# Layer-0 message sums: deeper buffering, one-hot widening shared by GpSimd and ScalarE, sums added straight into X, and batched layer-norm statistics

A Trainium2 kernel in raw Bass, reviewed for correctness before it was run.

## The reference

~~~python
import numpy as np
import jax
import jax.numpy as jnp
def _softmax(x, axis=-1):
    return jax.nn.softmax(x, axis=axis)
def _gelu(x):
    return jax.nn.gelu(x, approximate=True)
def _silu(x):
    return jax.nn.silu(x)
def _sigmoid(x):
    return jax.nn.sigmoid(x)
def _layernorm(x, axis=-1, eps=1e-05):
    m = jnp.mean(x, axis=axis, keepdims=True)
    v = jnp.var(x, axis=axis, keepdims=True)
    return (x - m) / jnp.sqrt(v + eps)
def _scatter_add(tgt, idx, src, axis=0):
    return tgt.at[idx].add(src)
def _segment_sum(src, seg, n):
    return jax.ops.segment_sum(src, seg, n)
kernel_name = 'mk_gnn_resnorm_d2_gnn_r8_074746'
def setup_inputs(seed: int=0):
    np.random.seed(seed)
    _w = jnp.asarray
    def _rec_inputs():
        import jax
        import jax.numpy as jnp
        _gk = jax.random.key(seed)
        x = -0.0006008 + 1.001 * jax.random.normal(jax.random.fold_in(_gk, 1), (6250, 128), jnp.float32)
        src = jax.random.randint(jax.random.fold_in(_gk, 2), (200000,), 0, 6250, jnp.int32)
        dst = jax.random.randint(jax.random.fold_in(_gk, 3), (200000,), 0, 6250, jnp.int32)
        _o = jnp.argsort(dst, stable=True)
        src = src[_o]
        dst = dst[_o]
        return (x, src, dst)
    x, src, dst = _rec_inputs()
    def _L0_gnn_setup():
        import jax, jax.numpy as jnp
        import numpy as np
        N_NODES = 2500
        N_EDGES = 80000
        CHANNEL = 128
        LEAKY_ALPHA = 0.2
        key = jax.random.key(seed)
        k_h, k_w, k_a, k_s, k_d = jax.random.split(key, 5)
        C = CHANNEL
        h = jax.random.normal(k_h, (N_NODES, C), dtype=jnp.float32)
        w = jax.random.normal(k_w, (2 * C, C), dtype=jnp.float32) * np.sqrt(2.0 / (3 * C))
        a = jax.random.normal(k_a, (C, 1), dtype=jnp.float32) * np.sqrt(2.0 / (C + 1))
        src = jax.random.randint(k_s, (N_EDGES,), 0, N_NODES, dtype=jnp.int32)
        dst = jax.random.randint(k_d, (N_EDGES,), 0, N_NODES, dtype=jnp.int32)
        return {'h': h, 'w': w, 'a': a, 'src': src, 'dst': dst}
    _L0_gnn_all = _L0_gnn_setup()
    _L0_gnn_in = {k: v for k, v in _L0_gnn_all.items() if k in ('w', 'a')}
    del _L0_gnn_all
    def _L1_gnn_setup():
        import jax, jax.numpy as jnp
        import numpy as np
        N = 12500
        E = 200000
        IN_DIM = 128
        HEADS = 4
        OUT_DIM = 32
        ALPHA = 0.2
        EPS = 1e-08
        key = jax.random.key(seed)
        k1, k2, k3, k4, k5, k6 = jax.random.split(key, 6)
        x = jax.random.normal(k1, (N, IN_DIM), dtype=jnp.float32)
        edge_index = jax.random.randint(k2, (2, E), 0, N, dtype=jnp.int64)
        W = jax.random.normal(k3, (IN_DIM, HEADS * OUT_DIM), dtype=jnp.float32) * (2.0 / IN_DIM) ** 0.5
        A_left = jax.random.normal(k4, (HEADS, OUT_DIM, 1), dtype=jnp.float32) * (2.0 / OUT_DIM) ** 0.5
        A_right = jax.random.normal(k5, (HEADS, OUT_DIM, 1), dtype=jnp.float32) * (2.0 / OUT_DIM) ** 0.5
        residual_projection = jax.random.normal(k6, (IN_DIM, HEADS * OUT_DIM), dtype=jnp.float32) * (2.0 / IN_DIM) ** 0.5
        return {'x': x, 'edge_index': edge_index, 'W': W, 'A_left': A_left, 'A_right': A_right, 'residual_projection': residual_projection}
    _L1_gnn_all = _L1_gnn_setup()
    _L1_gnn_in = {k: v for k, v in _L1_gnn_all.items() if k in ('W', 'A_left', 'A_right', 'residual_projection')}
    del _L1_gnn_all
    return {'x': x, 'src': src, 'dst': dst, 'L0_gnn_w': _L0_gnn_in['w'], 'L0_gnn_a': _L0_gnn_in['a'], 'L1_gnn_W': _L1_gnn_in['W'], 'L1_gnn_A_left': _L1_gnn_in['A_left'], 'L1_gnn_A_right': _L1_gnn_in['A_right'], 'L1_gnn_residual_projection': _L1_gnn_in['residual_projection']}
def reference(x, src, dst, L0_gnn_w, L0_gnn_a, L1_gnn_W, L1_gnn_A_left, L1_gnn_A_right, L1_gnn_residual_projection):
    import jax
    import jax.numpy as jnp
    def _L0_gnn_ref(h, w, a, src, dst):
        import jax, jax.numpy as jnp
        import numpy as np
        N_NODES = 2500
        N_EDGES = 80000
        CHANNEL = 128
        LEAKY_ALPHA = 0.2
        N = h.shape[0]
        hi = h[src]
        hj = h[dst]
        hij = jnp.concatenate([hi, hj], axis=-1)
        e = jnp.matmul(jax.nn.leaky_relu(jnp.matmul(hij, w), LEAKY_ALPHA), a)
        exp_e = jnp.exp(e)
        denom = jax.ops.segment_sum(exp_e, src, num_segments=N)
        att = exp_e / denom[src]
        out = jax.ops.segment_sum(hi * att, dst, num_segments=N)
        return out
    def _L1_gnn_ref(x, edge_index, W, A_left, A_right, residual_projection):
        import jax, jax.numpy as jnp
        import numpy as np
        N = 12500
        E = 200000
        IN_DIM = 128
        HEADS = 4
        OUT_DIM = 32
        ALPHA = 0.2
        EPS = 1e-08
        n = x.shape[0]
        H = jnp.matmul(x, W).reshape(n, HEADS, OUT_DIM).transpose(1, 0, 2)
        H_s = jnp.einsum('hnd,hd->hn', H, A_left[..., 0])
        H_t = jnp.einsum('hnd,hd->hn', H, A_right[..., 0])
        src = edge_index[0]
        tgt = edge_index[1]
        s = H_s[:, src] + H_t[:, tgt]
        s = jnp.where(s >= 0, s, ALPHA * s)
        s = jnp.exp(s - jnp.max(s))
        denom = jnp.zeros((HEADS, n), dtype=s.dtype).at[:, src].add(s)
        alpha = s / (denom[:, src] + EPS)
        H_sf = H[:, tgt]
        agg = jnp.zeros((HEADS, n, OUT_DIM), dtype=H.dtype).at[:, src].add(alpha[..., None] * H_sf)
        agg = agg + jnp.matmul(x, residual_projection).reshape(n, HEADS, OUT_DIM).transpose(1, 0, 2)
        res = agg.transpose(1, 0, 2).reshape(n, HEADS * OUT_DIM)
        return jax.nn.elu(res)
    edge_index = jnp.stack([src, dst])
    x = _layernorm(x + _L0_gnn_ref(x, L0_gnn_w, L0_gnn_a, src, dst), axis=-1)
    x = _layernorm(x + _L1_gnn_ref(x, edge_index, L1_gnn_W, L1_gnn_A_left, L1_gnn_A_right, L1_gnn_residual_projection), axis=-1)
    return x
_drawn_inputs = setup_inputs
def setup_inputs(seed=0):
    import zlib
    import numpy as np
    out = dict(_drawn_inputs(seed))
    spreads = {}
    factors = {}
    for name, (base, spread) in spreads.items():
        noise = np.random.default_rng([zlib.crc32(name.encode()), seed]).standard_normal(out[name].shape)
        drawn = base * np.exp(spread * noise) if base else spread * noise
        out[name] = jnp.asarray(drawn.astype(out[name].dtype))
    for name, factor in factors.items():
        out[name] = (out[name] * factor).astype(out[name].dtype)
    return out
~~~

## The kernel before

This version passed the check below.

Parts that the change does not touch are left out, as marked.

~~~python
from contextlib import ExitStack
import concourse.bass as bass
from concourse import mybir
F32 = mybir.dt.float32
BF16 = mybir.dt.bfloat16
I32 = mybir.dt.int32
U32 = mybir.dt.uint32
ALU = mybir.AluOpType
ACT = mybir.ActivationFunctionType
AX = mybir.AxisListType
RMAX = bass.bass_isa.ReduceOp.max
P = 128
C = 128
HEADS = 4
D = C // HEADS
ALPHA = 0.2
LN_EPS = 1e-5
SM_EPS = 1e-8
NEVER = -1e30
LIMIT = 80.0
ENGINES = mybir.ALL_ENGINES
EP = 125
CZ = C + 2
W_T = 36
WIN = P * W_T
STEP, SAMPLED = 100, 80
class Stage(ExitStack):
# ... lines 28 to 30 left out
    def semaphore(self, name):
        self.semaphores.append(self.nc.alloc_semaphore(name))
# ... lines 33 to 55 left out
NBK = 49
PAIRS = 25
SCORE_COLS = 32
GX = 7
LOADS_1, AHEAD_1 = 3, 5
R_BYTES = 4 * P
CHUNK = 7
FIRST_WINDOWS = 2
# ... lines 64 to 78 left out
def bin_windows(nc, k, PQ, rows, wide_rows, src_rows, X, x, src, dst, e0):
    NB, RING, E = NBK, 3, dst.shape[0]
    LANE_G, BLK_G, SUB_B, SUB_T, SPREADS = 8, 7, 7, 6, 4
    HALF, LATE = W_T // 2, 8
    EARLY = W_T - LATE
    SAME, FIRST, SECOND = 37 * W_T, FIRST_WINDOWS, 4
    F32R = mybir.dt.float32r
    with Stage(nc) as ctx:
        def sb(name, shape, dt=F32):
            return ctx.enter_context(nc.sbuf_tensor(f"bin_{name}", shape, dt))
        def ps(name, shape, dt=F32):
            return ctx.enter_context(nc.psum_tensor(f"bin_{name}", shape, dt))
        s = {n: ctx.semaphore("bin_" + n) for n in (
# ... lines 92 to 95 left out
        read = [ctx.semaphore(f"bin_read{h}") for h in range(2)]
        second_read = ctx.semaphore("bin_second_read")
# ... lines 98 to 409 left out
def score_edges(nc, k, PQ, rows, e0, den_out, flag, edges):
    NB, PER = NBK, 13
    R = PAIRS * PER
    HOTS, EARLY, RING, LANES = 3, 3, 4, 3
# ... lines 414 to 421 left out
    with Stage(nc) as ctx:
        def sb(name, shape, dt=F32):
            return ctx.enter_context(nc.sbuf_tensor(f"sc_{name}", shape, dt))
        def ps(name, shape, dt=F32):
            return ctx.enter_context(nc.psum_tensor(f"sc_{name}", shape, dt))
        s = {n: ctx.semaphore("sc_" + n) for n in (
# ... lines 428 to 430 left out
        last_loaded = ctx.semaphore("sc_last_loaded")
# ... lines 432 to 468 left out
        DEN = 14
# ... lines 470 to 485 left out
        LAST = slots(PAIRS - 1)[1][-1] + 1
        with nc.Block() as block:
# ... lines 488 to 503 left out
            def _(dve):
                ch = Chain(dve, s["chain"])
                def make(r):
# ... lines 507 to 511 left out
                    nc.vector.tensor_scalar(hot[:, r % HOTS, 0:early, :, 0:nw, :], bytes_of(r)[:, 0:early, :, 0:nw, :],
                                            k.part1[:, 0:1], None, ALU.is_equal).then_inc(s["hot"], 1)
                def leaky(r):
                    pair, step, b0, w, nw = of(r)
# ... lines 516 to 518 left out
                    nc.vector.scalar_tensor_tensor(out=y, in0=z, scalar=ALPHA, in1=y, op0=ALU.mult, op1=ALU.add
                                                   ).then_inc(s["leaky"], 1)
                def take_rest(pair):
                    n0, nw = 2 * pair, (2 if pair < PAIRS - 1 else 1)
                    dve.wait_ge(s["part_high"], pair + 1)
                    if pair >= 1:
                        dve.wait_ge(s["part_middle"], pair)
                        dve.wait_ge(s["parts"], pair)
                    nc.vector.tensor_tensor(rest[:, 0:nw], e0[:, n0:n0 + nw, 0:NB], ep[:, pair % 2, 0:nw, :, 0], ALU.subtract
                                            ).then_inc(s["part_rest"], 1)
                def take_low(pair):
                    nw = 2 if pair < PAIRS - 1 else 1
                    dve.wait_ge(s["part_middle"], pair + 1)
                    nc.vector.tensor_tensor(ep[:, pair % 2, 0:nw, :, 2], rest[:, 0:nw], ep[:, pair % 2, 0:nw, :, 1], ALU.subtract
                                            ).then_inc(s["parts"], 1)
                def lane_hot(pair, i):
                    c = pair * DEN + i
                    o, b0 = den_items(pair)[i]
                    if c >= LANES:
                        dve.wait_ge(s["added"], c - LANES + 1)
                    if i == 0:
                        dve.wait_ge(s["staged"], pair + 1)
                    compare_lanes(nc, k, ohs[:, c % LANES], lane_pairs[:, pair % 2, o, b0:b0 + GX, :]).then_inc(s["lane_hot"], 1)
                nc.vector.memset(zeros[:], 0.0)
                ch.link(nc.vector.memset(spread[:], 0.0))
# ... lines 544 to 583 left out
            def _(pe):
                def gather(r):
                    pair, step, b0, w, nw = of(r)
                    pe.wait_ge(s["hot"], r + 1)
                    if r >= 2:
                        pe.wait_ge(s["leaky"], r - 1)
# ... lines 590 to 621 left out
                def add(pair, i):
# ... lines 623 to 627 left out
                    for b in range(GX):
                        at = 3 * (b0 + b)
                        ins = nc.tensor.matmul(nps[:, at:at + 3], ohs[:, c % LANES, b, :], ep[:, pair % 2, o, b0 + b, :],
                                               start=False, stop=False, skip_group_check=True)
                    ins.then_inc(s["added"], 1)
                pe.wait_ge(s["const"], 1)
                for r in range(LAST + 1):
                    if r < R:
                        gather(r)
                    if r == 12:
                        pe.wait_ge(s["counted"], 2)
                        nc.tensor.matmul(cps, k.ones[:], count[:, 0:1], start=True, stop=False)
                        nc.tensor.matmul(cps, k.ones[:], count[:, 1:2], start=False, stop=True).then_inc(s["count_summed"], 1)
                    if r == 18:
                        pe.wait_ge(s["flagged"], 1)
                        nc.tensor.matmul(nps[:, 0:3 * NB], k.ident_b[:], zeros[:], start=True, stop=False).then_inc(s["opened"], 1)
                    pair, step = divmod(r - 2, PER)
                    if 2 <= r < R + 2 and (step % 2 == 1 or step == PER - 1):
# ... lines 646 to 648 left out
                    for pair in due("turn", r):
                        turn(pair)
                nc.tensor.matmul(nps[:, 0:3 * NB], k.ident_b[:], zeros[:], start=False, stop=True).then_inc(s["closed"], 1)
            @block.scalar
            def _(act):
                def make(r):
                    pair, step, b0, w, nw = of(r)
                    c = late_steps(r)
# ... lines 657 to 690 left out
                def take_high(pair):
                    n0, nw = 2 * pair, (2 if pair < PAIRS - 1 else 1)
                    act.wait_ge(s["exp"], pair + 1)
                    if pair >= 2:
                        act.wait_ge(s["added"], (pair - 1) * DEN)
                    nc.scalar.copy(ep[:, pair % 2, 0:nw, :, 0], e0[:, n0:n0 + nw, 0:NB]).then_inc(s["part_high"], 1)
                def take_middle(pair):
                    nw = 2 if pair < PAIRS - 1 else 1
                    act.wait_ge(s["part_rest"], pair + 1)
                    nc.scalar.copy(ep[:, pair % 2, 0:nw, :, 1], rest[:, 0:nw]).then_inc(s["part_middle"], 1)
                def stage(pair):
                    if pair >= 2:
                        act.wait_ge(s["lane_hot"], (pair - 1) * DEN)
                    nw = 2 if pair < PAIRS - 1 else 1
                    nc.scalar.copy(lane_pairs[:, pair % 2, 0:nw], k.SL[:, 0, 2 * pair:2 * pair + nw, 0:NB].unsqueeze(3)
                                   .to_broadcast([P, nw, NB, 2])).then_inc(s["staged"], 1)
                act.wait_ge(s["const"], 1)
                make(0)
                for r in range(LAST):
# ... lines 710 to 721 left out
                    for pair in due("middle", r):
                        take_middle(pair)
def compare_lanes(nc, k, out, lanes):
    pairs = [P, GX, P // 2, 2]
    return nc.vector.tensor_tensor(out.rearrange("p i (u v) -> p i u v", v=2),
                                   k.iota_b[:].rearrange("p (u v) -> p u v", v=2).unsqueeze(1).to_broadcast(pairs),
                                   lanes.unsqueeze(2).to_broadcast(pairs), ALU.is_equal)
def layer0_sums(nc, k, parts, xs, den, src_rows, e0, X, S, mean_var):
    NB, PER = NBK, NBK // GX
    R = NB * PER
    RING, LOADS, SPLIT = 3, 4, 4
    BY_SCALAR = (2, 4, 6)
    F32R = mybir.dt.float32r
    with Stage(nc) as ctx:
        def sb(name, shape, dt=F32):
            return ctx.enter_context(nc.sbuf_tensor(f"l0_{name}", shape, dt))
        def ps(name, shape, dt=F32):
            return ctx.enter_context(nc.psum_tensor(f"l0_{name}", shape, dt))
        s = {n: ctx.semaphore("l0_" + n) for n in (
            "chain", "scaled", "scaled_late", "part_high", "part_rest", "part_middle", "part_low",
            "hot", "staged", "lane", "lane_wide", "gathered", "messages", "late_messages", "high", "low", "added", "taken", "summed", "stats")}
        loaded = [ctx.semaphore(f"l0_loaded{h}") for h in range(LOADS)]
        rden = sb("rden", [P, k.NI])
        got = sb("got", [P, LOADS, GX * P], BF16)
        hot = sb("src_onehot", [P, RING, GX, P], BF16)
        lane, lane_wide = sb("lane", [P, 2, GX, P], BF16), sb("lane_wide", [P, 2, GX, P], F32R)
        lane_pairs = sb("lane_pairs", [P, 2, NB, 2], BF16)
        msg, halves = sb("messages", [P, 2, GX, C]), sb("message_halves", [P, 2, SPLIT, 2, C], F32R)
        stats = sb("stats", [P, 2, 6])
        gps = ps("gathered", [P, 2, 1024])
        acc = ps("acc", [P, 2, 512])
        def chunk(c):
# ... lines 754 to 760 left out
        with nc.Block() as block:
            @block.sync
            def _(sp):
                for u in range(R):
                    n, g = divmod(u, PER)
                    if u >= LOADS:
                        sp.wait_ge(s["hot"], u - LOADS + 1)
                    sp.dma_start(got[:, u % LOADS], src_rows[n, g * GX:(g + 1) * GX].rearrange("b l -> (b l)").partition_broadcast(P)
                                 ).then_inc(loaded[u % LOADS], 16)
            @block.vector
            def _(dve):
# ... lines 772 to 775 left out
                def part_rest(c):
                    wait_scaled(dve, c)
                    dve.wait_ge(s["part_high"], c + 1)
                    nc.vector.tensor_tensor(xs[:, chunk(c), :], xs[:, chunk(c), :], parts[:, chunk(c), 0, :], ALU.subtract
                                            ).then_inc(s["part_rest"], 1)
                def part_low(c):
                    dve.wait_ge(s["part_middle"], c + 1)
                    nc.vector.tensor_tensor(parts[:, chunk(c), 2, :], xs[:, chunk(c), :], parts[:, chunk(c), 1, :], ALU.subtract
                                            ).then_inc(s["part_low"], 1)
                def make(u):
                    dve.wait_ge(loaded[u % LOADS], 16 * (u // LOADS + 1))
                    if u >= RING:
                        dve.wait_ge(s["gathered"], u - RING + 1)
                    nc.vector.tensor_scalar(hot[:, u % RING].rearrange("p i l -> p (i l)"), got[:, u % LOADS], k.part1[:, 0:1],
                                            None, ALU.is_equal).then_inc(s["hot"], 1)
                def weigh(t):
                    n, g = divmod(t, PER)
                    dve.wait_ge(s["gathered"], t + 1)
                    if t >= 2:
                        dve.wait_ge(s["low"], t - 1)
                    nc.vector.tensor_tensor(msg[:, t % 2, 0:SPLIT], gps[:, t % 2, 0:SPLIT * P].rearrange("p (i c) -> p i c", i=SPLIT),
                                            e0[:, n, g * GX:g * GX + SPLIT].unsqueeze(2).to_broadcast([P, SPLIT, C]), ALU.mult
                                            ).then_inc(s["messages"], 1)
                def take_low(t):
                    dve.wait_ge(s["high"], t + 1)
                    nc.vector.tensor_tensor(halves[:, t % 2, :, 1, :], msg[:, t % 2, 0:SPLIT], halves[:, t % 2, :, 0, :], ALU.subtract
                                            ).then_inc(s["low"], 1)
                def take(n):
                    dve.wait_ge(s["added"], (n + 1) * PER)
                    nc.vector.tensor_reduce(S[:, n, :], acc[:, n % 2, 0:2 * C].rearrange("p (q c) -> p c q", q=2), AX.X, ALU.add
                                            ).then_inc(s["taken"], 1)
                def measure(n):
                    dve.wait_ge(s["summed"], n + 1)
                    nc.vector.bn_stats(stats[:, n % 2, :], X[:, n, :]).then_inc(s["stats"], 1)
                def average(n):
                    dve.wait_ge(s["stats"], n + 1)
                    nc.vector.bn_aggr(mean_var[:, n, :], stats[:, n % 2, :])
                def find_lanes(t):
                    n, g = divmod(t, PER)
                    if t >= 2:
                        dve.wait_ge(s["lane_wide"], t - 1)
                    if g == 0:
                        dve.wait_ge(s["staged"], n + 1)
                    compare_lanes(nc, k, lane[:, t % 2], lane_pairs[:, n % 2, g * GX:(g + 1) * GX, :]).then_inc(s["lane"], 1)
                ch.link(nc.vector.tensor_scalar(den, den, 1.1754944e-38, None, ALU.max))
                ch.link(nc.vector.reciprocal(rden[:], den))
                scale(0)
                scale(1)
                part_rest(0)
                for t in range(-2, R):
                    c = t + 3
                    if c + 1 < PER and c + 1 not in BY_SCALAR:
                        scale(c + 1)
                    if c < PER:
                        part_rest(c)
                    if c - 1 < PER:
                        part_low(c - 1)
                    if t + 2 < R:
                        make(t + 2)
                    if t >= 0:
                        weigh(t)
                    if 0 <= t + 1 < R:
                        find_lanes(t + 1)
                    if t >= 0:
                        take_low(t)
                    if t >= PER and t % PER == 2:
                        take(t // PER - 1)
                    if t >= PER and t % PER == 4:
                        measure(t // PER - 1)
                    if t >= PER and t % PER == 5:
                        average(t // PER - 1)
                take(NB - 1)
                measure(NB - 1)
                average(NB - 1)
            @block.gpsimd
            def _(pool):
                for n in range(NB):
                    pool.wait_ge(s["taken"], n + 1)
                    nc.gpsimd.tensor_tensor(X[:, n, :], X[:, n, :], S[:, n, :], ALU.add).then_inc(s["summed"], 1)
            @block.tensor
            def _(pe):
                def gather(t):
                    n, g = divmod(t, PER)
                    pe.wait_ge(s["hot"], t + 1)
                    if n == 0:
                        pe.wait_ge(s["part_low"], g + 1)
                    if t >= 2:
                        pe.wait_ge(s["messages"], t - 1)
                        pe.wait_ge(s["late_messages"], t - 1)
                    for i in range(GX):
                        for q in range(3):
                            ins = nc.tensor.matmul(gps[:, t % 2, i * P:(i + 1) * P], hot[:, t % RING, i, :],
                                                   parts[:, g * GX + i, q, :], start=(q == 0), stop=(q == 2))
                    ins.then_inc(s["gathered"], 1)
                def add_up(t):
                    n, g = divmod(t, PER)
                    pe.wait_ge(s["late_messages"], t + 1)
                    pe.wait_ge(s["lane_wide"], t + 1)
                    if g == 0 and n >= 2:
                        pe.wait_ge(s["taken"], n - 1)
                    for i in range(SPLIT, GX):
                        nc.tensor.matmul(acc[:, n % 2, 0:C], lane_wide[:, t % 2, i, :].bitcast(F32), msg[:, t % 2, i, :],
                                         start=(g == 0 and i == SPLIT), stop=False, skip_group_check=True)
                    pe.wait_ge(s["low"], t + 1)
                    for i in range(SPLIT):
                        last = g == PER - 1 and i == SPLIT - 1
                        ins = nc.tensor.matmul(acc[:, n % 2, 0:2 * C], lane_wide[:, t % 2, i, :],
                                               halves[:, t % 2, i].rearrange("p h c -> p (h c)"), start=False, stop=last,
                                               skip_group_check=True)
                    ins.then_inc(s["added"], 1)
                for t in range(-1, R):
                    if t + 1 < R:
                        gather(t + 1)
                    if t >= 0:
                        add_up(t)
            @block.scalar
            def _(act):
                def scale(c):
                    for b in range(c * GX, (c + 1) * GX):
                        ins = nc.scalar.activation(xs[:, b, :], X[:, b, :], ACT.Copy, scale=rden[:, b:b + 1])
                    ins.then_inc(s["scaled_late"], 1)
                def part_high(c):
                    wait_scaled(act, c)
                    nc.scalar.copy(parts[:, chunk(c), 0, :], xs[:, chunk(c), :]).then_inc(s["part_high"], 1)
                def part_middle(c):
                    act.wait_ge(s["part_rest"], c + 1)
                    nc.scalar.copy(parts[:, chunk(c), 1, :], xs[:, chunk(c), :]).then_inc(s["part_middle"], 1)
                def widen(t):
                    act.wait_ge(s["lane"], t + 1)
                    if t >= 2:
                        act.wait_ge(s["added"], t - 1)
                    nc.scalar.copy(lane_wide[:, t % 2], lane[:, t % 2]).then_inc(s["lane_wide"], 1)
                def weigh_late(t):
                    n, g = divmod(t, PER)
                    act.wait_ge(s["gathered"], t + 1)
                    if t >= 2:
                        act.wait_ge(s["added"], t - 1)
                    for i in range(SPLIT, GX):
                        b = g * GX + i
                        ins = nc.scalar.activation(msg[:, t % 2, i, :], gps[:, t % 2, i * P:(i + 1) * P], ACT.Copy,
                                                   scale=e0[:, n, b:b + 1])
                    ins.then_inc(s["late_messages"], 1)
                def take_high(t):
                    act.wait_ge(s["messages"], t + 1)
                    nc.scalar.copy(halves[:, t % 2, :, 0, :], msg[:, t % 2, 0:SPLIT]).then_inc(s["high"], 1)
                def stage(n):
                    if n >= 2:
                        act.wait_ge(s["lane"], (n - 1) * PER)
                    nc.scalar.copy(lane_pairs[:, n % 2], k.SL[:, 1, n, 0:NB].unsqueeze(2).to_broadcast([P, NB, 2])
                                   ).then_inc(s["staged"], 1)
                stage(0)
                act.wait_ge(s["chain"], 2)
# ... lines 928 to 930 left out
                part_middle(0)
                part_high(2)
                part_middle(1)
                widen(0)
                for t in range(R):
                    c = t + 3
                    if c < PER:
                        if c in BY_SCALAR:
                            scale(c)
                        part_high(c)
                    if c - 1 < PER:
                        part_middle(c - 1)
                    weigh_late(t)
                    take_high(t)
                    if t + 1 < R:
                        widen(t + 1)
                    if t % PER == 3 and t // PER + 1 < NB:
                        stage(t // PER + 1)
def rows_ahead(S):
# ... lines 950 to 962 left out
def norm_and_project(nc, k, X, mean_var, hp, R, got, S, wide_rows):
    NB, PER = NBK, 3
    HW, W = C + 2 * HEADS, 2 * C + 2 * HEADS
    G = -(-NB // PER)
    with Stage(nc) as ctx:
        def sb(name, shape, dt=F32):
            return ctx.enter_context(nc.sbuf_tensor(f"np_{name}", shape, dt))
        def ps(name, shape):
            return ctx.enter_context(nc.psum_tensor(f"np_{name}", shape, F32))
        s = {n: ctx.semaphore("np_" + n) for n in (
# ... lines 973 to 982 left out
        with nc.Block() as block:
# ... lines 984 to 988 left out
            def _(dve):
                ch = Chain(dve, s["chain"])
                def norm(g):
                    for b in range(g * PER, g * PER + count(g)):
                        ins = nc.vector.tensor_scalar(X[:, b, :], X[:, b, :], mean_var[:, b, 0:1], rstd[:, b:b + 1], ALU.subtract, ALU.mult)
                    ins.then_inc(s["normed"], 1)
                def take_rest(g):
                    dve.wait_ge(s["high"], g + 1)
                    if g >= 2:
                        dve.wait_ge(s["low"], g - 1)
                    nc.vector.tensor_tensor(rest[:, g % 2, 0:count(g), :], product(g), hp[:, blocks(g), 0, :], ALU.subtract
                                            ).then_inc(s["rest"], 1)
                def take_low(g):
                    dve.wait_ge(s["middle"], g + 1)
                    nc.vector.tensor_tensor(hp[:, blocks(g), 2, :], rest[:, g % 2, 0:count(g), :], hp[:, blocks(g), 1, :],
                                            ALU.subtract).then_inc(s["low"], 1)
                ch.link(nc.vector.tensor_scalar(dev[:], mean_var[:, :, 1], LN_EPS, None, ALU.add))
                nc.vector.memset(R[:, NB:, :], 0.0)
# ... lines 1007 to 1042 left out
            def _(act):
# ... lines 1044 to 1049 left out
                def take_high(g):
                    act.wait_ge(s["product"], g + 1)
                    nc.scalar.copy(hp[:, blocks(g), 0, :], product(g)).then_inc(s["high"], 1)
                def keep(g):
                    nc.scalar.copy(R[:, blocks(g), :], rps[:, g % 2, 0:count(g) * C].rearrange("p (i c) -> p i c", c=C)
# ... lines 1055 to 1067 left out
def layer1(nc, k, hp, got, wide_rows, spare, X, S, den4):
    NB, PER, AHEAD = NBK, NBK // GX, 9
    R = NB * PER
    RING = AHEAD + 2
    CW, HP, FIRST = C + HEADS, 3 * HEADS, 28
    SPLIT, F32R = 3, mybir.dt.float32r
    with Stage(nc) as ctx:
        def sb(name, shape, dt=F32):
            return ctx.enter_context(nc.sbuf_tensor(f"l1_{name}", shape, dt))
        def ps(name, shape, dt=F32):
            return ctx.enter_context(nc.psum_tensor(f"l1_{name}", shape, dt))
        s = {n: ctx.semaphore("l1_" + n) for n in (
# ... lines 1080 to 1093 left out
        with nc.Block() as block:
            @block.sync
            def _(sp):
                for u in range(LOADS_1 + AHEAD_1, R):
                    turn = (u - LOADS_1 - AHEAD_1) // LOADS_1
                    sp.wait_ge(s["hot"], u - LOADS_1 + 1 if turn else u - LOADS_1 - AHEAD_1 + 1)
                    load_rows(sp, k, got, S, wide_rows, u)
            @block.vector
            def _(dve):
                ch = Chain(dve, s["chain"])
                def make(u):
                    rows, arrived, count = place_of_rows(k, got, S, u)
                    dve.wait_ge(arrived, count)
                    if u >= RING:
                        dve.wait_ge(s["gathered"], u - RING + 1)
                    if u >= 2:
                        dve.wait_ge(s["scored"], u - 1)
                    at, to = u % 2, 2 + u % RING
                    nc.vector.tensor_scalar(hot[:, at:to + 1:to - at].rearrange("p a i l -> p a (i l)"), rows,
                                            k.part1[:, 0:1], None, ALU.is_equal).then_inc(s["hot"], 1)
                def take_scores(b, bank, i, j):
                    nc.vector.tensor_reduce(
                        parts[:, i:j, :], sps[:, bank, 0:(j - i) * HP].rearrange("p (i q e) -> p i e q", q=3, e=HEADS),
                        AX.X, ALU.add).then_inc(s["last_read" if bank else "first_read"], 1)
                def lift(b, bank, i, j):
                    dve.wait_ge(s["last_read" if bank else "first_read"], b + 1)
# ... lines 1120 to 1135 left out
                def find_top(b):
# ... lines 1137 to 1140 left out
                    nc.vector.tensor_reduce(top[:, b % 2:b % 2 + 1], score[:, b % 2].rearrange("p i e -> p (i e)"), AX.X, ALU.max
                                            ).then_inc(s["top"], 1)
                def weigh(t):
                    b, g = divmod(t, PER)
                    dve.wait_ge(s["gathered"], t + 1)
                    if g == 0:
                        dve.wait_ge(s["exp"], b + 1)
                    if t >= 2:
                        dve.wait_ge(s["added"], t - 1)
                    w = GX - 1
                    nc.vector.tensor_tensor(
                        msg[:, t % 2, 0:w, 0:C].rearrange("p i (e d) -> p i e d", e=HEADS),
                        gps[:, t % 2, 0:w * P].rearrange("p (i e d) -> p i e d", i=w, e=HEADS),
                        weight[:, b % 2, g * GX:g * GX + w, :].unsqueeze(3).to_broadcast([P, w, HEADS, D]), ALU.mult
                    ).then_inc(s["messages"], 1)
                def take_low(t):
                    dve.wait_ge(s["high"], t + 1)
                    nc.vector.tensor_tensor(halves[:, t % 2, :, 1, :], msg[:, t % 2, 0:SPLIT, :], halves[:, t % 2, :, 0, :],
                                            ALU.subtract).then_inc(s["low"], 1)
                def find_lanes(t):
                    b, g = divmod(t, PER)
                    dve.wait_ge(s["staged"], b + 1)
                    if t >= 2:
                        dve.wait_ge(s["lane_wide"], t - 1)
                    compare_lanes(nc, k, lane[:, t % 2], win[:, b % 2, g * GX:(g + 1) * GX, :]).then_inc(s["lane"], 1)
                nc.vector.tensor_scalar(never[:], k.ident_b[:], NEVER, None, ALU.mult).then_inc(s["const"], 1)
# ... lines 1167 to 1333 left out
G = 8
COPIES = 4
class General:
    def __init__(self, nc, k, ctx, tag, src, dst):
# ... lines 1338 to 1342 left out
        def sb(name, shape, dt=F32):
            return ctx.enter_context(nc.sbuf_tensor(f"{tag}_{name}", shape, dt))
# ... lines 1345 to 1350 left out
        self.bank_a = ctx.enter_context(nc.psum_tensor(f"{tag}_bank_a", [P, 2, 512], F32))
        self.bank_b = ctx.enter_context(nc.psum_tensor(f"{tag}_bank_b", [P, 2, 512], F32))
        self.bank_c = ctx.enter_context(nc.psum_tensor(f"{tag}_bank_c", [P, 512], F32))
        self.turns = ctx.semaphore(f"{tag}_pool_turns")
        self.accs = [nc.dram_tensor(f"{tag}_acc{c}", (self.NP + P, C), F32, kind="Internal").ap()
                     for c in range(COPIES)]
        self.prepare(nc, k, ctx, src, dst)
    def table(self, nc, name, width):
        return nc.dram_tensor(f"{self.tag}_{name}", (self.NP, width), F32, kind="Internal").ap()
    def blocks(self, table):
        return table[0:self.NP].rearrange("(b p) c -> p b c", p=P)
    def prepare(self, nc, k, ctx, src, dst):
        tag = self.tag
        zero = k.S_zero
        ld, zs, ready, io, chain = (ctx.semaphore(f"{tag}_{n}") for n in (
            "loaded", "cleared", "zeros_ready", "part_ready", "part_chain"))
        part_i = ctx.enter_context(nc.sbuf_tensor(f"{tag}_part_i", [P, 1], I32))
        part = ctx.enter_context(nc.sbuf_tensor(f"{tag}_part", [P, 1], F32))
# ... lines 1369 to 1391 left out
def general_project(nc, k, g, name, X, weights, stores):
    width = weights.shape[1]
    tag = f"{g.tag}_{name}"
    with Stage(nc) as ctx:
        def pair(n):
            return [ctx.semaphore(f"{tag}_{n}{h}") for h in range(2)]
        xb, xt = (ctx.enter_context(nc.sbuf_tensor(f"{tag}_{n}", [P, 2, C], F32)) for n in ("block", "turned"))
        stage = ctx.enter_context(nc.sbuf_tensor(f"{tag}_stage", [P, 2, width], F32))
        picked, turned, xt_ok, mul, staged, stored = (pair(n) for n in (
            "picked", "turned_ok", "turned_in_sbuf", "product", "staged", "stored"))
        PER = 16 * len(stores)
# ... lines 1403 to 1440 left out
def general_scores(nc, k, g, tab_a, tab_b, width, combine, steps):
    with Stage(nc) as ctx:
        def pair(n):
            return [ctx.semaphore(f"{g.tag}_score_{n}{h}") for h in range(2)]
        idx_ready, gathered, used = (pair(n) for n in ("indices", "gathered", "used"))
        chain = ctx.semaphore(f"{g.tag}_score_chain")
        PER = 16 * 2 * G
# ... lines 1448 to 1481 left out
def general_denominators(nc, k, g, weight, heads, prepare_weights, den):
    HI, K = k.NI, 4
    L, W = g.T // (2 * K), heads * HI
    with Stage(nc) as ctx:
        def sb(name, shape, dt=F32):
            return ctx.enter_context(nc.sbuf_tensor(f"{g.tag}_den_{name}", shape, dt))
        def sem(name):
            return ctx.semaphore(f"{g.tag}_den_{name}")
# ... lines 1490 to 1544 left out
def general_sums(nc, k, g, table, pick, key, weigh, S, R):
    with Stage(nc) as ctx:
        def sb(name, shape, dt=F32):
            return ctx.enter_context(nc.sbuf_tensor(f"{g.tag}_sum_{name}", shape, dt))
        def sem(name):
            return ctx.semaphore(f"{g.tag}_sum_{name}")
# ... lines 1551 to 1557 left out
        PER, STEPS = 16 * G, 7
        SPI = 2 * G // COPIES
# ... lines 1560 to 1675 left out
def general_layer0(nc, k, src, dst, X, a0, S, R, e0):
    e = e0[:].rearrange("p a b -> p (a b)")
    with Stage(nc) as ctx:
# ... lines 1679 to 1681 left out
        a_row = ctx.enter_context(nc.sbuf_tensor("g0_a_row", [P, C], F32))
        den = ctx.enter_context(nc.sbuf_tensor("g0_den", [P, k.NI], F32))
        al, xs_st = ctx.semaphore("g0_a_loaded"), ctx.semaphore("g0_xs_stored")
# ... lines 1685 to 1710 left out
def general_layer1(nc, k, src, dst, X, S, R, den4):
    with Stage(nc) as ctx:
# ... lines 1713 to 1715 left out
        s1 = ctx.enter_context(nc.sbuf_tensor("g1_s1", [P, g.T, HEADS], F32))
        den = ctx.enter_context(nc.sbuf_tensor("g1_den", [P, HEADS * k.NI], F32))
        top = ctx.enter_context(nc.sbuf_tensor("g1_top", [P, 2], F32))
        mx, rl = ctx.semaphore("g1_max"), ctx.semaphore("g1_residual")
        HW = C + 2 * HEADS
# ... lines 1721 to 1763 left out
def load_and_place(nc, k, sb, X, x, src, dst, w0, a0, w1, a_left, a_right, w_res):
    N, E = x.shape[0], dst.shape[0]
    NFULL, NREST = N // P, N % P
    T, NS, NW = E // SAMPLED, E // SAMPLED // STEP, k.NW
# ... lines 1768 to 1775 left out
    with Stage(nc) as ctx:
        psum = ctx.enter_context(nc.psum_tensor("const_psum", [P, 512], F32))
        wpsum = ctx.enter_context(nc.psum_tensor("win_psum", [P, 512], F32))
        s = {n: ctx.semaphore("const_" + n) for n in (
# ... lines 1780 to 1859 left out
def scale_rows(nc, k, tag, X, den, xs):
    NB = k.NI
    with Stage(nc) as ctx:
        scc = ctx.semaphore(f"{tag}_chain")
        rden = ctx.enter_context(nc.sbuf_tensor(f"{tag}_rden", [P, NB], F32))
# ... lines 1865 to 1871 left out
def add_and_norm(nc, k, tag, X, S):
    NB = k.NI
    with Stage(nc) as ctx:
        stat = ctx.enter_context(nc.sbuf_tensor(f"{tag}_stat", [P, NB], F32))
        ask = ctx.enter_context(nc.sbuf_tensor(f"{tag}_ask", [P, 1], F32))
        chain, a_req, a_done = (ctx.semaphore(f"{tag}_{n}") for n in (
# ... lines 1878 to 1908 left out
def elu_and_norm(nc, k, X, S, R, den4, eps, out):
    NB, PER, BANKS, N = NBK, 4, 8, out.shape[0]
    G = -(-NB // PER)
    BATCHES = ((0, 4), (4, 8), (8, G))
    BY_VECTOR = (10, 11, 12)
    with Stage(nc) as ctx:
        def sb(name, shape, dt=F32):
            return ctx.enter_context(nc.sbuf_tensor(f"fin_{name}", shape, dt))
        s = {n: ctx.semaphore("fin_" + n) for n in (
# ... lines 1918 to 1922 left out
        total = ctx.enter_context(nc.psum_tensor("fin_total", [P, BANKS, 512], F32))
# ... lines 1924 to 2087 left out
def gnn_program(nc, x, src, dst, w0, a0, w1, a_left, a_right, w_res, out):
    N, E = x.shape[0], src.shape[0]
# ... lines 2090 to 2093 left out
    with Stage(nc) as ctx:
        def sb(name, shape, dt=F32):
            return ctx.enter_context(nc.sbuf_tensor(name, shape, dt))
        X = sb("X", [P, k.NI, C])
# ... lines 2098 to 2104 left out
        k.x_loaded, k.x_first = ctx.semaphore("x_loaded"), ctx.semaphore("x_first")
        k.zero_read, k.first_read = ctx.semaphore("zero_read"), ctx.semaphore("first_read")
        k.stored = [ctx.semaphore(f"rows_stored{h}") for h in range(2)]
        k.score_rows = [ctx.semaphore(f"score_rows{h}") for h in range(2)]
        k.rows_ahead = [ctx.semaphore(f"rows_ahead{h}") for h in range(AHEAD_1)]
        k.rows_loaded = [ctx.semaphore(f"rows_loaded{h}") for h in range(LOADS_1)]
# ... lines 2111 to 2119 left out
        with ExitStack() as scope:
            load_and_place(nc, k, lambda n, s, d=F32: scope.enter_context(nc.sbuf_tensor(n, s, d)), X, x, src, dst, w0, a0, w1,
                           a_left, a_right, w_res)
        flag = sb("flag", [P, 1], I32)
        rows = nc.dram_tensor("edge_rows", (PAIRS, 2 * NBK, 2, P), mybir.dt.uint8, kind="Internal").ap()
        wide_rows = nc.dram_tensor("edge_rows_wide", (NBK // GX, 2 * NBK, GX, P), BF16, kind="Internal").ap()
        src_rows = nc.dram_tensor("edge_rows_src", (NBK, NBK, P), BF16, kind="Internal").ap()
        with ExitStack() as scope:
            placed = scope.enter_context(nc.sbuf_tensor("placed", [P, 3, NBK, W_T], BF16))
            k.placed, k.key, k.lo = placed, placed[:, 0], placed[:, 1:3]
            k.slo, k.dlo = k.lo[:, 0], k.lo[:, 1]
            PQ = scope.enter_context(nc.sbuf_tensor("pq", [P, NBK, 2, 2 * C], mybir.dt.float32r))
# ... lines 2132 to 2140 left out
        def binned_layer0():
            with ExitStack() as scope:
                xp = scope.enter_context(nc.sbuf_tensor("xp", [P, NBK, 3, C], BF16))
                layer0_sums(nc, k, xp, R, den[:], src_rows, e0, X, S, mean_var)
        def binned_layer1():
            with ExitStack() as scope:
                hp = scope.enter_context(nc.sbuf_tensor("hp", [P, k.NI, 3, C + 2 * HEADS], BF16))
                got = scope.enter_context(nc.sbuf_tensor("rows_got", [P, LOADS_1, 2, GX * P], BF16))
# ... lines 2149 to 2158 left out
_INS = ["x", "src", "dst", "L0_gnn_w", "L0_gnn_a", "L1_gnn_W", "L1_gnn_A_left", "L1_gnn_A_right",
        "L1_gnn_residual_projection"]
def kernel(**inputs):
# ... lines 2162 to 2167 left out
    for name in _INS:
        a = _np.ascontiguousarray(inputs[name])
        arrays[f"in_{name}_dram"] = a
        args.append(nc.dram_tensor(f"in_{name}_dram", a.shape, _mybir.dt.from_np(a.dtype), kind="ExternalInput").ap())
    n, c = inputs["x"].shape
    args.append(nc.dram_tensor("out_0_dram", (n, c), _mybir.dt.float32, kind="ExternalOutput").ap())
# ... lines 2174 to 2177 left out
~~~

## The change

The change lengthens the layer-0 pipeline so that gathers run two steps ahead of the accumulating matmuls and the low halves are formed one step after the weighing. Messages, halves and lane one-hots get three slots, the source one-hots four and the loaded rows five. GpSimd widens four of the seven lane blocks and ScalarE the other three, while VectorE adds both halves of the accumulator directly into `X`. The per-block `bn_aggr` gives way to one batched merge of the even and odd statistics of all 49 blocks, and a fifth message block moves from the fp32 matmul to the split float32r matmul.

~~~diff
--- before.py
+++ after.py
@@ -728,9 +728,9 @@
                                    lanes.unsqueeze(2).to_broadcast(pairs), ALU.is_equal)
 def layer0_sums(nc, k, parts, xs, den, src_rows, e0, X, S, mean_var):
     NB, PER = NBK, NBK // GX
     R = NB * PER
-    RING, LOADS, SPLIT = 3, 4, 4
+    RING, LOADS, KEPT, SPLIT, BANK, WIDENED = 4, 5, 3, 5, 4, 4
     BY_SCALAR = (2, 4, 6)
     F32R = mybir.dt.float32r
     with Stage(nc) as ctx:
         def sb(name, shape, dt=F32):
@@ -738,17 +738,17 @@
         def ps(name, shape, dt=F32):
             return ctx.enter_context(nc.psum_tensor(f"l0_{name}", shape, dt))
         s = {n: ctx.semaphore("l0_" + n) for n in (
             "chain", "scaled", "scaled_late", "part_high", "part_rest", "part_middle", "part_low",
-            "hot", "staged", "lane", "lane_wide", "gathered", "messages", "late_messages", "high", "low", "added", "taken", "summed", "stats")}
+            "hot", "staged", "lane", "lane_wide", "gathered", "messages", "late_messages", "high", "low", "late_wide", "added", "taken", "summed", "stats")}
         loaded = [ctx.semaphore(f"l0_loaded{h}") for h in range(LOADS)]
         rden = sb("rden", [P, k.NI])
         got = sb("got", [P, LOADS, GX * P], BF16)
         hot = sb("src_onehot", [P, RING, GX, P], BF16)
-        lane, lane_wide = sb("lane", [P, 2, GX, P], BF16), sb("lane_wide", [P, 2, GX, P], F32R)
+        lane, lane_wide = sb("lane", [P, KEPT, GX, P], BF16), sb("lane_wide", [P, KEPT, GX, P], F32R)
         lane_pairs = sb("lane_pairs", [P, 2, NB, 2], BF16)
-        msg, halves = sb("messages", [P, 2, GX, C]), sb("message_halves", [P, 2, SPLIT, 2, C], F32R)
-        stats = sb("stats", [P, 2, 6])
+        msg, halves = sb("messages", [P, KEPT, GX, C]), sb("message_halves", [P, KEPT, SPLIT, 2, C], F32R)
+        stats, apart = sb("stats", [P, NB, 6]), sb("apart", [P, NB])
         gps = ps("gathered", [P, 2, 1024])
         acc = ps("acc", [P, 2, 512])
         def chunk(c):
             return slice(c * GX, (c + 1) * GX)
@@ -790,69 +790,87 @@
                                             None, ALU.is_equal).then_inc(s["hot"], 1)
                 def weigh(t):
                     n, g = divmod(t, PER)
                     dve.wait_ge(s["gathered"], t + 1)
-                    if t >= 2:
-                        dve.wait_ge(s["low"], t - 1)
-                    nc.vector.tensor_tensor(msg[:, t % 2, 0:SPLIT], gps[:, t % 2, 0:SPLIT * P].rearrange("p (i c) -> p i c", i=SPLIT),
-                                            e0[:, n, g * GX:g * GX + SPLIT].unsqueeze(2).to_broadcast([P, SPLIT, C]), ALU.mult
+                    if t >= KEPT:
+                        dve.wait_ge(s["low"], t - KEPT + 1)
+                    nc.vector.tensor_tensor(msg[:, t % KEPT, 0:BANK], gps[:, t % 2, 0:BANK * P].rearrange("p (i c) -> p i c", i=BANK),
+                                            e0[:, n, g * GX:g * GX + BANK].unsqueeze(2).to_broadcast([P, BANK, C]), ALU.mult
                                             ).then_inc(s["messages"], 1)
                 def take_low(t):
                     dve.wait_ge(s["high"], t + 1)
-                    nc.vector.tensor_tensor(halves[:, t % 2, :, 1, :], msg[:, t % 2, 0:SPLIT], halves[:, t % 2, :, 0, :], ALU.subtract
-                                            ).then_inc(s["low"], 1)
+                    nc.vector.tensor_tensor(halves[:, t % KEPT, :, 1, :], msg[:, t % KEPT, 0:SPLIT], halves[:, t % KEPT, :, 0, :],
+                                            ALU.subtract).then_inc(s["low"], 1)
                 def take(n):
                     dve.wait_ge(s["added"], (n + 1) * PER)
-                    nc.vector.tensor_reduce(S[:, n, :], acc[:, n % 2, 0:2 * C].rearrange("p (q c) -> p c q", q=2), AX.X, ALU.add
-                                            ).then_inc(s["taken"], 1)
+                    nc.vector.tensor_tensor(X[:, n, :], X[:, n, :], acc[:, n % 2, 0:C], ALU.add).then_inc(s["taken"], 1)
+                def take_rest(n):
+                    dve.wait_ge(s["taken"], n + 1)
+                    nc.vector.tensor_tensor(X[:, n, :], X[:, n, :], acc[:, n % 2, C:2 * C], ALU.add).then_inc(s["summed"], 1)
                 def measure(n):
                     dve.wait_ge(s["summed"], n + 1)
-                    nc.vector.bn_stats(stats[:, n % 2, :], X[:, n, :]).then_inc(s["stats"], 1)
-                def average(n):
-                    dve.wait_ge(s["stats"], n + 1)
-                    nc.vector.bn_aggr(mean_var[:, n, :], stats[:, n % 2, :])
+                    nc.vector.bn_stats(stats[:, n, :], X[:, n, :]).then_inc(s["stats"], 1)
+                def average():
+                    dve.wait_ge(s["stats"], NB)
+                    even, odd = stats[:, :, 0:3], stats[:, :, 3:6]
+                    ch.link(nc.vector.tensor_tensor(mean_var[:, :, 0], even[:, :, 1], odd[:, :, 1], ALU.add))
+                    ch.link(nc.vector.tensor_tensor(apart[:], even[:, :, 1], odd[:, :, 1], ALU.subtract))
+                    nc.vector.tensor_tensor(stats[:, :, 0], even[:, :, 2], odd[:, :, 2], ALU.add)
+                    ch.link(nc.vector.tensor_tensor(apart[:], apart[:], apart[:], ALU.mult))
+                    nc.vector.tensor_scalar(mean_var[:, :, 0], mean_var[:, :, 0], 0.5, None, ALU.mult)
+                    ch.link(nc.vector.scalar_tensor_tensor(out=apart[:], in0=apart[:], scalar=C / 4.0, in1=stats[:, :, 0], op0=ALU.mult,
+                                                           op1=ALU.add))
+                    nc.vector.tensor_scalar(mean_var[:, :, 1], apart[:], 1.0 / C, None, ALU.mult)
                 def find_lanes(t):
                     n, g = divmod(t, PER)
-                    if t >= 2:
-                        dve.wait_ge(s["lane_wide"], t - 1)
+                    if t >= KEPT:
+                        dve.wait_ge(s["lane_wide"], t - KEPT + 1)
+                        dve.wait_ge(s["late_wide"], t - KEPT + 1)
                     if g == 0:
                         dve.wait_ge(s["staged"], n + 1)
-                    compare_lanes(nc, k, lane[:, t % 2], lane_pairs[:, n % 2, g * GX:(g + 1) * GX, :]).then_inc(s["lane"], 1)
+                    compare_lanes(nc, k, lane[:, t % KEPT], lane_pairs[:, n % 2, g * GX:(g + 1) * GX, :]).then_inc(s["lane"], 1)
                 ch.link(nc.vector.tensor_scalar(den, den, 1.1754944e-38, None, ALU.max))
                 ch.link(nc.vector.reciprocal(rden[:], den))
                 scale(0)
                 scale(1)
                 part_rest(0)
-                for t in range(-2, R):
-                    c = t + 3
+                for t in range(-3, R + 1):
+                    c = t + 4
                     if c + 1 < PER and c + 1 not in BY_SCALAR:
                         scale(c + 1)
                     if c < PER:
                         part_rest(c)
                     if c - 1 < PER:
                         part_low(c - 1)
-                    if t + 2 < R:
-                        make(t + 2)
-                    if t >= 0:
-                        weigh(t)
+                    if t + 3 < R:
+                        make(t + 3)
                     if 0 <= t + 1 < R:
                         find_lanes(t + 1)
-                    if t >= 0:
-                        take_low(t)
+                    if t >= 1:
+                        take_low(t - 1)
+                    if 0 <= t < R:
+                        weigh(t)
                     if t >= PER and t % PER == 2:
                         take(t // PER - 1)
+                    if t >= PER and t % PER == 3:
+                        take_rest(t // PER - 1)
                     if t >= PER and t % PER == 4:
                         measure(t // PER - 1)
-                    if t >= PER and t % PER == 5:
-                        average(t // PER - 1)
                 take(NB - 1)
+                take_rest(NB - 1)
                 measure(NB - 1)
-                average(NB - 1)
+                average()
             @block.gpsimd
             def _(pool):
-                for n in range(NB):
-                    pool.wait_ge(s["taken"], n + 1)
-                    nc.gpsimd.tensor_tensor(X[:, n, :], X[:, n, :], S[:, n, :], ALU.add).then_inc(s["summed"], 1)
+                def widen(t):
+                    pool.wait_ge(s["lane"], t + 1)
+                    if t >= 2:
+                        pool.wait_ge(s["low"], t - 1)
+                    if t >= KEPT:
+                        pool.wait_ge(s["added"], t - KEPT + 1)
+                    nc.gpsimd.tensor_copy(lane_wide[:, t % KEPT, 0:WIDENED], lane[:, t % KEPT, 0:WIDENED]).then_inc(s["lane_wide"], 1)
+                for t in range(R):
+                    widen(t)
             @block.tensor
             def _(pe):
                 def gather(t):
                     n, g = divmod(t, PER)
@@ -870,23 +888,24 @@
                 def add_up(t):
                     n, g = divmod(t, PER)
                     pe.wait_ge(s["late_messages"], t + 1)
                     pe.wait_ge(s["lane_wide"], t + 1)
+                    pe.wait_ge(s["late_wide"], t + 1)
                     if g == 0 and n >= 2:
-                        pe.wait_ge(s["taken"], n - 1)
+                        pe.wait_ge(s["summed"], n - 1)
                     for i in range(SPLIT, GX):
-                        nc.tensor.matmul(acc[:, n % 2, 0:C], lane_wide[:, t % 2, i, :].bitcast(F32), msg[:, t % 2, i, :],
+                        nc.tensor.matmul(acc[:, n % 2, 0:C], lane_wide[:, t % KEPT, i, :].bitcast(F32), msg[:, t % KEPT, i, :],
                                          start=(g == 0 and i == SPLIT), stop=False, skip_group_check=True)
                     pe.wait_ge(s["low"], t + 1)
                     for i in range(SPLIT):
                         last = g == PER - 1 and i == SPLIT - 1
-                        ins = nc.tensor.matmul(acc[:, n % 2, 0:2 * C], lane_wide[:, t % 2, i, :],
-                                               halves[:, t % 2, i].rearrange("p h c -> p (h c)"), start=False, stop=last,
+                        ins = nc.tensor.matmul(acc[:, n % 2, 0:2 * C], lane_wide[:, t % KEPT, i, :],
+                                               halves[:, t % KEPT, i].rearrange("p h c -> p (h c)"), start=False, stop=last,
                                                skip_group_check=True)
                     ins.then_inc(s["added"], 1)
-                for t in range(-1, R):
-                    if t + 1 < R:
-                        gather(t + 1)
+                for t in range(-2, R):
+                    if t + 2 < R:
+                        gather(t + 2)
                     if t >= 0:
                         add_up(t)
             @block.scalar
             def _(act):
@@ -899,26 +918,27 @@
                     nc.scalar.copy(parts[:, chunk(c), 0, :], xs[:, chunk(c), :]).then_inc(s["part_high"], 1)
                 def part_middle(c):
                     act.wait_ge(s["part_rest"], c + 1)
                     nc.scalar.copy(parts[:, chunk(c), 1, :], xs[:, chunk(c), :]).then_inc(s["part_middle"], 1)
-                def widen(t):
-                    act.wait_ge(s["lane"], t + 1)
-                    if t >= 2:
-                        act.wait_ge(s["added"], t - 1)
-                    nc.scalar.copy(lane_wide[:, t % 2], lane[:, t % 2]).then_inc(s["lane_wide"], 1)
                 def weigh_late(t):
                     n, g = divmod(t, PER)
                     act.wait_ge(s["gathered"], t + 1)
-                    if t >= 2:
-                        act.wait_ge(s["added"], t - 1)
-                    for i in range(SPLIT, GX):
+                    if t >= KEPT:
+                        act.wait_ge(s["added"], t - KEPT + 1)
+                    for i in range(BANK, GX):
                         b = g * GX + i
-                        ins = nc.scalar.activation(msg[:, t % 2, i, :], gps[:, t % 2, i * P:(i + 1) * P], ACT.Copy,
+                        ins = nc.scalar.activation(msg[:, t % KEPT, i, :], gps[:, t % 2, i * P:(i + 1) * P], ACT.Copy,
                                                    scale=e0[:, n, b:b + 1])
                     ins.then_inc(s["late_messages"], 1)
                 def take_high(t):
                     act.wait_ge(s["messages"], t + 1)
-                    nc.scalar.copy(halves[:, t % 2, :, 0, :], msg[:, t % 2, 0:SPLIT]).then_inc(s["high"], 1)
+                    act.wait_ge(s["late_messages"], t + 1)
+                    nc.scalar.copy(halves[:, t % KEPT, :, 0, :], msg[:, t % KEPT, 0:SPLIT]).then_inc(s["high"], 1)
+                def widen_late(t):
+                    act.wait_ge(s["lane"], t + 1)
+                    if t >= KEPT:
+                        act.wait_ge(s["added"], t - KEPT + 1)
+                    nc.scalar.copy(lane_wide[:, t % KEPT, WIDENED:GX], lane[:, t % KEPT, WIDENED:GX]).then_inc(s["late_wide"], 1)
                 def stage(n):
                     if n >= 2:
                         act.wait_ge(s["lane"], (n - 1) * PER)
                     nc.scalar.copy(lane_pairs[:, n % 2], k.SL[:, 1, n, 0:NB].unsqueeze(2).to_broadcast([P, NB, 2])
@@ -930,21 +950,21 @@
                 part_high(1)
                 part_middle(0)
                 part_high(2)
                 part_middle(1)
-                widen(0)
+                part_high(3)
+                part_middle(2)
                 for t in range(R):
-                    c = t + 3
+                    c = t + 4
                     if c < PER:
                         if c in BY_SCALAR:
                             scale(c)
                         part_high(c)
                     if c - 1 < PER:
                         part_middle(c - 1)
                     weigh_late(t)
+                    widen_late(t)
                     take_high(t)
-                    if t + 1 < R:
-                        widen(t + 1)
                     if t % PER == 3 and t // PER + 1 < NB:
                         stage(t // PER + 1)
 def rows_ahead(S):
     return S[:, 10:45, :].rearrange("p b c -> p (b c)").bitcast(BF16).rearrange("p (u a x) -> p u a x", u=AHEAD_1, a=2)
~~~

## The check

The check is the build for the chip, then a run in the instruction-level simulator with its race detector on. The run must end, and the outputs must be finite and agree with the reference within bounds. The ways it can end:

A. it passes
B. a data race: two accesses to the same memory (SBUF, PSUM or DRAM) that nothing orders, a PSUM bank conflict among them
C. a semaphore race: a wait that different increments can meet, or an increment or clear that is not ordered with a wait and can change what the wait sees
D. deadlock or hang: instructions wait on each other for ever, whether the build finds the cycle, the simulator stops, or the run times out
E. NaN or inf turns up in an output or on the way
F. wrong values: finite, but they differ from the reference by more than the check allows
G. a read of memory that was never written or still holds another tile's data, or an access out of bounds
H. the build refuses the kernel: no space, an operand or instruction that the hardware rules do not allow, or a check of the builder such as low-precision accumulation
I. the chip stops the program with an error

## The review, before the run

Here PER = 7 and R = 343.

**Messages (3 slots).** VectorE writes blocks 0–3 and ScalarE blocks 4–6. Block 4 now has a ScalarE writer and a VectorE reader.
- `take_high(t)` waits for both `messages` and `late_messages` at t+1. `take_low(t)` waits for `high`, so it inherits both.
- Reuse by `weigh(t)` waits `low >= t-2`, so `take_low(t-3)` is done, and with it `take_high(t-3)`.
- Reuse by `weigh_late(t)` waits `added >= t-2`. `add_up(t-3)` itself waited for `low >= t-2`, so the VectorE read of block 4 is covered as well. Safe.

**Halves.** `take_high(t)` has no wait of its own on `added`. `weigh_late(t)` and `widen_late(t)` come before it on ScalarE and wait `added >= t-2`. `take_low` inherits that through `high`. Safe.

**Lane and lane_wide.** The two writers cover disjoint blocks, 0:4 and 4:7. Each waits for `added` before reusing a slot. PE waits for both `lane_wide` and `late_wide` at t+1. `find_lanes(t)` waits for both at t-2 before rewriting `lane`. The narrow values are 0 and 1, so the GpSimd copy to float32r is exact.

**hot, got and lane_pairs.** `make(u)` waits `gathered >= u-3` with RING 4. The load waits `hot >= u-4` with LOADS 5, each slot having its own semaphore. `stage(n)` waits `lane >= 7(n-1)`, so block n-2 has been fully read.

**PSUM.** VectorE still reads only columns 0:512 of a `gps` slot and ScalarE only 512:896, which are different banks. `gather(t)` waits for both readers of t-2. In `acc`, the start flag moves to i = 5, the first matmul issued for that block. It clears the whole bank, so columns C:2C are overwritten by the first halves matmul and accumulate after that. Rewriting a bank waits `summed >= n-1`, after `take_rest(n-2)`.

**Progress.**
- VectorE trip t needs `high >= t`. ScalarE reaches that from `weigh(t-1)` and `add_up(t-4)`; the latter needs `take_low(t-4)` from VectorE trip t-3.
- `weigh(t)` needs `gather(t)`, which sits behind `add_up(t-3)` and so needs `take_low(t-3)` from trip t-2.
- GpSimd's extra `low >= t-1` wait points two steps back and closes no cycle.
- In the prologue, `part_high(3)` needs `scale(3)`, which VectorE issues at t = -2 before `part_rest(2)`. `part_rest(4)` waits for ScalarE trip 0, which needs only `part_rest(3)` before `part_middle(3)`.
- At the tail, `take_low(342)` runs at t = 343. The last in-loop `take`, `take_rest` and `measure` for n = 47 fall at 338, 339 and 340, and block 48 follows the loop.

**X.** ScalarE's last read, `scale(6)`, precedes its trip-2 messages. `take(0)` waits `added >= 7`, so it is ordered after that read. `take_rest` waits `taken`, and `measure` waits `summed`. `S` is no longer written here; later stages are seen to use it as a row buffer and as an output.

**Statistics.** With 64 even and 64 odd elements, mean = (me+mo)/2 and M2 = M2e + M2o + 32·(me−mo)². 32 is `C / 4.0`, and the division by C is right. Links cover every dependent read. The unlinked write of `stats[:, :, 0]` precedes the linked squaring, and VectorE finishes in order. This assumes that `bn_stats` yields count, mean and count times variance for each half.

**Space.** The stage grows from about 39 KB to about 60 KB per partition. With `xp` at 37.6 KB that makes about 98 KB. That is less than `PQ` plus `placed` (111 KB), but `S` and `R` may not be live then. Layer 1's visible buffers come to a similar size, and the chip leaves about 208 KiB usable.

The place that deserves least trust is `average()`, for its reliance on that six-value layout. Next come the unseen SBUF total and the builder's view of a GpSimd float32r output.

A 0.85, B 0.04, C 0.01, D 0.02, E 0.005, F 0.03, G 0.01, H 0.03, I 0.005.
Forecast: A.

## The result

The version passed the check. It also gave the right result on a Trainium2 chip.

## Which parts matter

Each of these was run through the same check:

- the change without its part at lines 801 to 854 (from `nc.vector.tensor_tensor(halves[:, t % 2, :, 1, :], msg[:, t % 2, 0:SPL`) of the kernel before: deadlocked ("DeadlockException: Deadlock detected! / simulate(): machine quiescent with 24 timeline(s) still parked — deadlock: /   core 0 I-24950: parked on SemWait { wait: SyncWait { sync_type: semaphore, id: 123, ant_name: Some("l0_hot"), wait_mode: sem_ge_imm, wait_value: Some(5), wait_reg: None }, receive_overhead_ns: 0 }")
- the change without its part at lines 874 to 888 (from `if g == 0 and n >= 2:`) of the kernel before: failed with a data race ("RaceCondition: Single-core race (core 0) / READ(l0_lane_wide) without proper synchronization with prior op WRITE(l0_lane_wide) which is Activation instruction #2281, but this READ is only synchronized with Activation instructions through #2280. / Prior Instruction I-42901 : ACT TensorCopy wait:S[l0_lane]>=1 out=[dt.float32r@l0_lane_wide_set+512:[[2688, 128], [1, 384]]] in=[dt.bfloat16@l0_lane_set+512:[[2688, 128], [1, 384]]]  update:S[l0_late_wide]++1")

## Why

The version passed, so the check found no race, deadlock or excessive error. The two runs with a part left out bear on `lane_wide`, which gained a second writer.

**Increments of `lane_wide`.** The change deletes ScalarE's `widen`. Only GpSimd's `widen` now increments the semaphore, once per trip for all 343 trips. The first run restored the old VectorE loop and the old GpSimd adder, so nothing incremented it.
- In the restored VectorE order, trip 1 is `make(3)`, `weigh(1)`, `find_lanes(2)`, `take_low(1)`. `make(4)` belongs to trip 2.
- `find_lanes(2)` waits for `lane_wide` to reach 1 and stops, so `hot` stays at 4.
- PE issues `gather(2)` and then stops in `add_up(0)` on the same count.
- Only the load u = 9 (9 − 5 + 1 = 5) and `gather(4)` wait for `hot` at 5. `gather(4)` lies behind `add_up(0)`, so the printed wait is the load's. It is a consequence of the missing producer.

This count is from the code; the message prints one of 24 parked timelines. The run says nothing on its own about the new trip order.

**Order of the second writer.** ScalarE's trip order is `weigh_late(t)`, `widen_late(t)`, `take_high(t)`. `late_messages` is incremented by the last instruction of `weigh_late`, one instruction before `widen_late`. Without `pe.wait_ge(s["late_wide"], t + 1)`, the matmuls on blocks 5 and 6 read `lane_wide` with nothing ordering them after the copy.

The second run reports this: the write is #2281 and the read is synchronized only through #2280. The printed write waits for `l0_lane` at 1, starts at 512 = 4·128, covers 384 = 3·128 columns and increments `l0_late_wide`, so it is `widen_late(0)`. Blocks 0 to 4 are read only after `pe.wait_ge(s["low"], t + 1)`. That follows `high`, hence `take_high(t)`, hence `widen_late(t)`. So the new wait is needed for the two blocks read early.

That run also restored `taken`, the `% 2` indices and the one-step-ahead gather. The race came first, so those are not separated.

**Message block 4.** `BANK` = 4 and `SPLIT` = 5 differ on purpose. VectorE reads gathered columns 0:512 and ScalarE 512:896, which are different PSUM banks. Block 4 is therefore written by ScalarE but split into halves. `act.wait_ge(s["late_messages"], t + 1)` in `take_high` orders that copy's own read of block 4 after the write, and `high` carries VectorE's `take_low` past it. Weighing up to `SPLIT` on VectorE would put both engines in one bank (not run).

**Accumulator reuse.** `take` and `take_rest` both read the bank. PE waits `pe.wait_ge(s["summed"], n - 1)`, so `take_rest(n-2)` is done. By itself, a wait on `taken` would prove only the first read done (not run in isolation).

The start flag is on the first matmul issued for the block, i = 5. By the Trainium skill's PSUM page it clears the bank's written bits, so columns C:2C are overwritten by the first halves matmul and accumulate afterwards.

**Statistics.** With 64 even and 64 odd elements, the merge weight is 64·64/128 = 32 = `C / 4.0`. A different weight would give wrong variances (not run). The passing outputs agree with reading `bn_stats` as count, mean and count times variance for each half.

The evidence does not settle whether three slots, or GpSimd's extra wait on `low`, are needed for correctness.

## On a chip

The version also gave the right result on a Trainium2 chip. A simulator pass alone would leave open whether float32r copies and matmuls round alike on both, on which nothing is shown. A PSUM bank conflict is among the races the check looks for; the skill's PSUM page says a collision on the chip raises an error and can corrupt data, and the code's split at column 512 keeps the reads of `gps` by VectorE and ScalarE in different banks.

## The review in hindsight

The forecast was right. The step that the two runs bear on was the `lane` and `lane_wide` paragraph: it counted two writers on disjoint blocks and found that "PE waits for both `lane_wide` and `late_wide` at t+1". The second run shows that removing the `late_wide` wait, along with its neighbours, produces a race on that tile.

The review could have gone one step further. It did not say that `late_messages` stops one ScalarE instruction short of `widen_late`, nor that blocks 5 and 6 are read before the `low` wait. That shows why the line is needed, beyond its being present.

It put least trust in the six-value layout of `bn_stats`, the SBUF total and the float32r output on GpSimd. These could not be settled from the visible code and turned out fine. The sizes it gave, about 39 KB growing to about 60 KB per partition, follow from the declared shapes. No real flaw.

## What to carry to other kernels

When one producer is split between two engines, count the increments of each semaphore again and check that every consumer is ordered after each part's writer before its first read of that part. A wait on the same engine's earlier instruction does not cover the next one: here `late_messages` ended one ScalarE instruction before the widening copy. When work moves to another engine, move its increment with it; a semaphore left without a producer can show up as a stuck wait on a different semaphore.
